# A change to a kernel

A Trainium2 kernel in raw Bass. Each change is traced through the code before it is run; then its result is given, and at the end why.

## The inputs

From the reference program:

~~~python
kernel_name = 'mk_gnn_resnorm_d1_gnn_r8_0db782'
_drawn_inputs = setup_inputs
def setup_inputs(seed: int=0):
    np.random.seed(seed)
    _w = jnp.asarray
    def _rec_inputs():
        import jax
        import jax.numpy as jnp
        _gk = jax.random.key(seed)
        x = -0.0001006 + 1 * jax.random.normal(jax.random.fold_in(_gk, 1), (6250, 96), jnp.float32)
        src = jax.random.randint(jax.random.fold_in(_gk, 2), (100000,), 0, 6250, jnp.int32)
        dst = jax.random.randint(jax.random.fold_in(_gk, 3), (100000,), 0, 6250, jnp.int32)
        _o = jnp.argsort(dst, stable=True)
        src = src[_o]
        dst = dst[_o]
        edge_attr_96 = 5.93493e-05 + 1.00006 * jax.random.normal(jax.random.fold_in(_gk, 11), (100000, 96), jnp.float32)
        return (x, src, dst, edge_attr_96)
    x, src, dst, edge_attr_96 = _rec_inputs()
    def _L0_gnn_setup():
        import jax, jax.numpy as jnp
        import numpy as np
        N_NODES = 6250
        N_EDGES = 100000
        IN_DIM = 96
        NUM_HEADS = 8
        HEAD_DIM = IN_DIM // NUM_HEADS
        key = jax.random.key(seed)
        ks = jax.random.split(key, 11)
        s = 1.0 / np.sqrt(IN_DIM)
        return {'x': jax.random.normal(ks[0], (N_NODES, IN_DIM), dtype=jnp.float32), 'edge_index': jax.random.randint(ks[1], (2, N_EDGES), 0, N_NODES, dtype=jnp.int64), 'edge_attr': jax.random.normal(ks[2], (N_EDGES, IN_DIM), dtype=jnp.float32), 'Wq': jax.random.normal(ks[3], (IN_DIM, IN_DIM), dtype=jnp.float32) * s, 'bq': jax.random.normal(ks[4], (IN_DIM,), dtype=jnp.float32) * s, 'Wk': jax.random.normal(ks[5], (IN_DIM, IN_DIM), dtype=jnp.float32) * s, 'bk': jax.random.normal(ks[6], (IN_DIM,), dtype=jnp.float32) * s, 'We': jax.random.normal(ks[7], (IN_DIM, IN_DIM), dtype=jnp.float32) * s, 'be': jax.random.normal(ks[8], (IN_DIM,), dtype=jnp.float32) * s, 'Wv': jax.random.normal(ks[9], (IN_DIM, IN_DIM), dtype=jnp.float32) * s, 'bv': jax.random.normal(ks[10], (IN_DIM,), dtype=jnp.float32) * s}
    _L0_gnn_all = _L0_gnn_setup()
    _L0_gnn_in = {k: v for k, v in _L0_gnn_all.items() if k in ('Wq', 'bq', 'Wk', 'bk', 'We', 'be', 'Wv', 'bv')}
    del _L0_gnn_all
    return {'x': x, 'src': src, 'dst': dst, 'edge_attr_96': edge_attr_96, 'L0_gnn_Wq': _L0_gnn_in['Wq'], 'L0_gnn_bq': _L0_gnn_in['bq'], 'L0_gnn_Wk': _L0_gnn_in['Wk'], 'L0_gnn_bk': _L0_gnn_in['bk'], 'L0_gnn_We': _L0_gnn_in['We'], 'L0_gnn_be': _L0_gnn_in['be'], 'L0_gnn_Wv': _L0_gnn_in['Wv'], 'L0_gnn_bv': _L0_gnn_in['bv']}
def setup_inputs(seed=0):
    import zlib
    import numpy as np
    out = dict(_drawn_inputs(seed))
    spreads = {}
    factors = {}
    for name, (base, spread) in spreads.items():
        noise = np.random.default_rng([zlib.crc32(name.encode()), seed]).standard_normal(out[name].shape)
        drawn = base * np.exp(spread * noise) if base else spread * noise
        out[name] = jnp.asarray(drawn.astype(out[name].dtype))
    for name, factor in factors.items():
        out[name] = (out[name] * factor).astype(out[name].dtype)
    return out
~~~

## The kernel

This version passes the check below. Parts that the changes do not touch are left out, as marked.

~~~python
import concourse.bass as bass
from concourse import mybir
from contextlib import ExitStack
P = 128
N = 6250
E = 100000
D = 96
H = 8
HD = D // H
DA = D + 1
T = 8
GE = T * P
NB = 96
TAIL_TILES = (8, 4, 2)
NG = NB + len(TAIL_TILES)
NW = -(-N // P)
NR = (NW + 1) * P
ML = D + H
EPS_Z = 1e-6
EPS_LN = 1e-5
U = 8
TURNS = NB // U
XG = 4
KV_CHUNKS = (4, 6, 10, 10, 8, 6, 4, 2)
Q_CHUNKS = (10, 10, 10, 10, 5, 5)
OT = NW
QB = 5
QW = 42
QR = 3 * QW
RB = 5
NX = NR + RB * P - P
ZT = 9
T1 = T + 1
BATCH_STEPS = 14
CUT = 5
PK, PT0 = 1, 4
PE_EDGES = (T - PT0) * P
OH, OH_FIRST = 14, 12
XP_CHUNKS = 5
OH_SHARE = 7
BATCH_PLACES = {(0, 2): (0,), (0, 4): (1,), (1, 0): (2,), (1, 4): (3,), (2, 0): (4,), (2, 2): (5,), (2, 4): (6,),
                (3, 2): (7,), (3, 4): (8,), (4, 2): (9,), (4, 3): (10,), (4, 4): (11,), (4, 5): (12,), (5, 4): (13,)}
LAST_SUMS = (9, 20)
def chunked(sizes):
    return [(sum(sizes[:c]), size) for c, size in enumerate(sizes)]
def lap(r, k, ring):
    return (U // ring) * r + k // ring + 1
def gnn_program(nc, xT, ones, xrows, src, src_picked, dst_group, dst_tile, eaT, w_node, w_edge, out):
    f32, bf16, i32 = mybir.dt.float32, mybir.dt.bfloat16, mybir.dt.int32
    ALU, ACT, AX = mybir.AluOpType, mybir.ActivationFunctionType, mybir.AxisListType
    kv_table = nc.dram_tensor("kv_table", (NR, 2 * D), f32, kind="Internal").ap()
    q_table = nc.dram_tensor("q_table", (NR, 3 * D), bf16, kind="Internal").ap()
    rel_table = nc.dram_tensor("rel_table", (NG, GE), bf16, kind="Internal").ap()
    range_table = nc.dram_tensor("range_table", (NG, 5), f32, kind="Internal").ap()
    acc_table = nc.dram_tensor("acc_table", (NX, ML), f32, kind="Internal").ap()
    ctx = ExitStack()
    with ctx:
        def sb(name, shape, dt):
            return ctx.enter_context(nc.sbuf_tensor(name, shape, dt))
        def ps(name, shape, dt):
            return ctx.enter_context(nc.psum_tensor(name, shape, dt))
        sems = []
        def sem(name):
            sems.append(ctx.enter_context(nc.semaphore(name)))
            return sems[-1]
        wn = sb("wn", [DA, 3 * D], f32)
        we = sb("we", [DA, D], f32)
        xt = sb("xt", [P, NR], f32)
        kv = sb("kv", [P, U, T, 2 * D], f32)
        kv_stage = kv[:].rearrange("p s t f -> p (s t) f")[:, 0:NR // P]
        q_parts = sb("q_parts", [P, NR // P, 3, D], bf16)
        q_rest = sb("q_rest", [P, 2, QB, D], f32)
        zeros = sb("zeros", [P, ZT * ML], f32)
        xg = sb("xg", [P, XG, T, D], f32)
        identity = sb("identity", [P, P], f32)
        dstg = sb("dstg", [NG, GE], i32)
        dstp = sb("dstp", [P, NG * T], i32)
        dst_masked = sb("dst_masked", [NG, GE], f32)
        ranges = sb("ranges", [NG, 12], f32)
        ranges_all = sb("ranges_all", [P, NG, 5], f32)
        qbase_all = sb("qbase_all", [P, NG, 2], f32)
        qbase_int = sb("qbase_int", [P, 2 * NG], i32)
        third = sb("third", [P, 2], i32)
        query_id = sb("query_id", [P, 1], f32)
        steps = sb("steps", [P, NG], f32)
        spans = sb("spans", [P, TURNS], f32)
        cut_int = sb("cut_int", [P, TURNS], i32)
        checks = sb("checks", [P, 16], f32)
        base_all = sb("base_all", [P, NG], f32)
        base_int = sb("base_int", [P, NG], i32)
        left_int = sb("left_int", [P, 1], i32)
        window = sb("window", [P, 1], f32)
        rel_group = sb("rel_group", [NG, GE], bf16)
        rel_tile = sb("rel_tile", [P, NG * T1], bf16)
        node_id = sb("node_id", [P, 1], f32)
        node_row = sb("node_row", [P, P], f32)
        src_wide = sb("src_wide", [P, PE_EDGES], i32)
        src_short = sb("src_short", [P, PE_EDGES], mybir.dt.int16)
        node_of = sb("node_of", [P, NW], f32)
        onehot = xg[:].rearrange("p k t d -> p (k t d)").bitcast(bf16).rearrange("p (s e) -> p s e", e=PE_EDGES)
        x_nodes = xt[:, 0:NW * D].rearrange("p (t d) -> p t d", d=D)
        onehot_more = xt[:, NW * D:NW * D + (OH - OH_FIRST) * PE_EDGES // 2].bitcast(bf16).rearrange(
            "p (s e) -> p s e", e=PE_EDGES)
        x_edges = xt[0:DA, NR - PE_EDGES:NR]
        idx = sb("idx", [P, U, T], i32)
        ea = sb("ea", [DA, 2, GE], f32)
        rel = sb("rel", [P, 4, GE], bf16)
        qwin = sb("qwin", [P, 2, 2, D], bf16)
        pick = sb("pick", [P, 2, GE], bf16)
        place = sb("place", [P, 2, T1, P], f32)
        qk = sb("qk", [P, T, D], f32)
        qke = sb("qke", [P, T, D], f32)
        logit = sb("logit", [P, T * H], f32)
        clipped = sb("clipped", [P, 2, T * H], f32)
        msg = sb("msg", [P, 2, T, ML], f32)
        accs = sb("accs", [P, 4, ML], f32)
        hb = sb("hb", [P, RB, ML], f32)
        xb = sb("xb", [P, RB, D], f32)
        yb = sb("yb", [P, RB, D], f32)
        y2 = sb("y2", [P, RB, D], f32)
# ... lines 121 to 152 left out
        turned, turned_up, conv_mm, conv_up = sem("turned"), sem("turned_up"), sem("conv_mm"), sem("conv_up")
        kv_in = [sem(f"kv_in{i}") for i in range(U)]
        ea_in = [sem(f"ea_in{i}") for i in range(2)]
        rel_in = [sem(f"rel_in{i}") for i in range(4)]
        qwin_in = [sem(f"qwin_in{i}") for i in range(2)]
        evac_done, acc_out = sem("evac_done"), sem("acc_out")
        hb_in, xb_in, ob_out = sem("hb_in"), sem("xb_in"), sem("ob_out")
        batch_steps, squared, batch_root = sem("batch_steps"), sem("squared"), sem("batch_root")
        xlast_in, last_out, ob_free = sem("xlast_in"), sem("last_out"), sem("ob_free")
        e_done, q_done, sum_done = sem("e_done"), sem("q_done"), sem("sum_done")
        pick_done, place_done = sem("pick_done"), sem("place_done")
        qk_done, qke_done, logit_done = sem("qk_done"), sem("qke_done"), sem("logit_done")
        clip_done, msg_done = sem("clip_done"), sem("msg_done")
        exp_done, wt_done = sem("exp_done"), sem("wt_done")
        last_steps, last_log, last_root, last_fin = sem("last_steps"), sem("last_log"), sem("last_root"), sem("last_fin")
        log_done, fin_done = sem("log_done"), sem("fin_done")
        x_in, x_hi, x_rest, x_mid, x_parts = sem("x_in"), sem("x_hi"), sem("x_rest"), sem("x_mid"), sem("x_parts")
        src_in, src_cast, oh_made, oh_used = sem("src_in"), sem("src_cast"), sem("oh_made"), sem("oh_used")
        picked_up, pconv_mm, pconv_up = sem("picked_up"), sem("pconv_mm"), sem("pconv_up")
        gathers_begun, stores_begun = sem("gathers_begun"), sem("stores_begun")
        def tiles(at):
            return TAIL_TILES[at - NB] if at >= NB else T
        def onehot_of(t):
            return onehot[:, t % OH] if t % OH < OH_FIRST else onehot_more[:, t % OH - OH_FIRST]
        def onehots(k):
            return range(OH_SHARE * (k - 1), OH_SHARE * k)
        def engine_turns(eng, body):
            for at in range(2 * U):
                body(at // U, at % U, at)
            with eng.Fori(2, TURNS - 1) as r:
                for k in range(U):
                    body(r, k, 2 * U + k)
            for at in range(NB - U, NG + 1):
                body(at // U, at % U, at)
        def edge_pass(first):
            def pooled(at):
                if not first or at < 2 * U or at % U != PK:
                    return tiles(at)
                return PT0 if at < NB else 0
            def load_rel(eng, r, k):
                eng.dma_start(rel[:, k % 4], rel_table[bass.ds(U * r + k, 1), :].broadcast_to([P, GE])
                              ).then_inc(rel_in[k % 4], 16)
            def load_idx(eng, g):
                eng.dma_start(idx[:, g % U], src[g]).then_inc(idx_in[g % U], 16)
            def load_ea(eng, r, k):
                eng.dma_start(ea[0:D, k % 2], eaT[bass.ds(U * r + k, 1)].rearrange("o d e -> (o d) e")
                              ).then_inc(ea_in[k % 2], 16)
            def load_windows(eng, r, k):
                _, bases = nc.values_load_multi_w_load_instructions(
                    qbase_int[0:1, bass.ds(2 * U * r + 2 * k, 2)], engines=[eng.engine], min_val=0, max_val=NR - QW)
                for h in range(2):
                    eng.dma_start(qwin[0:QR, k % 2, h],
                                  q_table[bass.ds(bases[h], QW), :].rearrange("p (s d) -> (p s) d", s=3)
                                  ).then_inc(qwin_in[k % 2], 16)
            with nc.Block() as block:
                @block.sync
                def _(sp):
                    if first:
                        sp.dma_start(wn[:], w_node).then_inc(w_in, 16)
                        for c, (tile, size) in enumerate(chunked(KV_CHUNKS)):
                            cols = slice(tile * P, (tile + size) * P)
                            sp.dma_start(xt[0:D, cols], xT[:, cols]).then_inc(xt_in[c], 16)
                            if c == 0:
                                sp.dma_start(xt[D:DA, :], ones).then_inc(ones_in, 16)
                            if c == 1:
                                sp.dma_start(dstg[:], dst_group).then_inc(dst_in, 16)
                                sp.dma_start(dstp[:], dst_tile).then_inc(dst_in, 16)
                        sp.dma_start(we[:], w_edge).then_inc(we_in, 16)
                        for s in range(2):
                            sp.dma_start(ea[D:DA, s], ones[:, 0:GE]).then_inc(we_in, 16)
                        for c, (tile, size) in enumerate(chunked(KV_CHUNKS)):
                            sp.wait_ge(kv_up, (tile + size) // 2)
                            sp.dma_start(kv_table[tile * P:(tile + size) * P, :].rearrange("(p t) f -> p t f", p=P),
                                         kv_stage[:, tile:tile + size]).then_inc(kv_out, 16)
                            if c == 0:
# ... lines 228 to 236 left out
                    def first_loads():
                        sp.wait_ge(rel_out, 16)
                        for g in range(3):
                            load_rel(sp, 0, g)
                        for g in range(2):
                            load_ea(sp, 0, g)
                    if first:
# ... lines 244 to 250 left out
                        sp.wait_ge(q_out, 16 * len(Q_CHUNKS))
                    else:
                        first_loads()
                    for g in range(2):
# ... lines 255 to 261 left out
                    def base_of(g):
                        return sp.value_load(base_int[0:1, bass.ds(g, 1)], min_val=0, max_val=NR - P)
                    def batch_out(r):
                        base = sp.value_load(cut_int[0:1, bass.ds(r - 1, 1)], min_val=0, max_val=NR - P)
                        sp.wait_ge(fin_done, r)
                        sp.dma_start(out[bass.ds(base, RB * P), :].rearrange("(p t) d -> p (t d)", p=P),
                                     ob[:].rearrange("p t d -> p (t d)")).then_inc(ob_out, 16)
                    def windows(r, k, at):
                        if at >= NB:
                            return
                        g = U * r + k
                        if first and at == 0:
                            sp.wait_ge(conv_mm, T // 2 * XG)
                            sp.dma_start(x_nodes.rearrange("p t d -> p (t d)"),
                                         xrows[0:NW * P, :].rearrange("(p t) d -> p (t d)", p=P)).then_inc(x_in, 16)
                        if first and k == 3 and at + U < NB:
                            if at >= U:
                                sp.wait_ge(src_cast, r)
                                sp.sem_inc(stores_begun, 1)
                            sp.dma_start(src_wide[:], src_picked[bass.ds(r + 1, 1), :].broadcast_to([P, PE_EDGES])
                                         ).then_inc(src_in, 16)
                        base = base_of(g)
                        if at >= 1:
                            sp.wait_ge(acc_out, 16 * g)
                            sp.sem_inc(stores_begun, 1)
                        if first and k == CUT + 1:
                            sp.wait_ge(hb_in, 16 * (r + 1))
                            sp.sem_inc(stores_begun, 1)
                        sp.wait_ge(evac_done, g + 1)
                        sp.dma_start(acc_table[bass.ds(base, P), :], accs[:, k % 4]).then_inc(acc_out, 16)
                        if first and k == CUT + 1 and at >= U:
                            batch_out(r)
                            sp.wait_ge(ob_out, 16 * r)
                            sp.sem_inc(ob_free, 1)
                        if first and k == CUT:
                            base = sp.value_load(cut_int[0:1, bass.ds(r, 1)], min_val=0, max_val=NR - P)
                            if at >= U:
                                sp.wait_ge(batch_steps, BATCH_STEPS * r - BATCH_STEPS + 4)
                                sp.sem_inc(stores_begun, 1)
                            sp.dma_start(xb[:].rearrange("p t d -> p (t d)"),
                                         xrows[bass.ds(base, RB * P), :].rearrange("(p t) d -> p (t d)", p=P)
                                         ).then_inc(xb_in, 16)
                            sp.wait_ge(acc_out, 16 * (g + 1))
                            sp.dma_start(hb[:].rearrange("p t f -> p (t f)"),
                                         acc_table[bass.ds(base, RB * P), :].rearrange("(p t) f -> p (t f)", p=P)
                                         ).then_inc(hb_in, 16)
                    if first:
                        sp.sem_inc(ob_free, 1)
                    engine_turns(sp, windows)
                    bases = [base_of(NB - 2), base_of(NB - 1), base_of(NB)]
                    if first:
                        for n in range(3):
                            sp.dma_start(xlast[:, n], xrows[bass.ds(bases[n], P), :]).then_inc(xlast_in, 16)
                        batch_out(TURNS)
                        sp.wait_ge(ob_out, 16 * TURNS)
                        for n in range(2):
                            sp.wait_ge(last_fin, n + 1)
                            if n == 1:
                                sp.wait_ge(last_out, 16)
                            sp.dma_start(out[bass.ds(bases[n], P), :], outw[:, n]).then_inc(last_out, 16)
                        sp.wait_ge(last_out, 32)
                    sp.wait_ge(acc_out, 16 * NB)
                    if first:
                        sp.wait_ge(last_fin, 3)
                        sp.dma_start(out[bass.ds(bases[2], P), :], outw[:, 2]).then_inc(last_out, 16)
                    sp.wait_ge(evac_done, NB + 1)
                    sp.dma_start(acc_table[bass.ds(bases[2], P), :], accs[:, NB % 4]).then_inc(acc_out, 16)
                    sp.wait_ge(acc_out, 16 * (NB + 1))
                    if first:
                        sp.wait_ge(last_out, 48)
                @block.gpsimd
                def _(pool):
                    if first:
                        nc.gpsimd.iota(node_id[:], pattern=[[0, 1]], base=0, channel_multiplier=1,
                                       allow_small_or_imprecise_dtypes=True).then_inc(ids_made, 1)
                        nc.gpsimd.iota(node_row[:], pattern=[[1, P]], base=0, channel_multiplier=0,
                                       allow_small_or_imprecise_dtypes=True).then_inc(ids_made, 1)
                        nc.gpsimd.iota(node_of[:], pattern=[[1, NW]], base=0, channel_multiplier=NW,
                                       allow_small_or_imprecise_dtypes=True).then_inc(ids_made, 1)
                    def gathers(r, k, at):
                        if at >= NG or pooled(at) == 0:
                            return
                        g = U * r + k
                        if at >= U:
                            pool.wait_ge(msg_done, g - U + 1)
                        if first and at == XG:
                            pool.wait_ge(kv_out, 16 * len(KV_CHUNKS))
                        pool.wait_ge(idx_in[k], 16 * (r + 1))
                        pool.sem_inc(gathers_begun, 1)
                        for t in range(pooled(at)):
                            sources = bass.IndirectOffsetOnAxis(ap=idx[:, k, t:t + 1], axis=0)
                            if first and at < XG:
                                pool.indirect_dma_start(xg[:, k, t], None, xrows, sources).then_inc(xg_in[k], 16)
                            else:
                                pool.indirect_dma_start(kv[:, k, t], None, kv_table, sources
                                                        ).then_inc(kv_in[k], 16)
                    engine_turns(pool, gathers)
                    for s in range(U):
                        groups = len(range(s, NG, U)) - (1 if first and s < XG else 0)
                        missing = (T - TAIL_TILES[s]) if s < len(TAIL_TILES) else 0
                        if first and s == PK:
                            missing = T * groups - T - PT0 * (TURNS - 2)
                        pool.wait_ge(kv_in[s], 16 * (T * groups - missing))
                    if first:
                        for s in range(XG):
                            pool.wait_ge(xg_in[s], 16 * T)
                    nc.gpsimd.dma_reset()
                @block.tensor
                def _(pe):
                    if first:
                        pe.wait_ge(w_in, 16)
                        pe.wait_ge(ones_in, 16)
                        for c, (tile, size) in enumerate(chunked(KV_CHUNKS)):
                            pe.wait_ge(xt_in[c], 16)
                            nodes = xt[0:DA, tile * P:(tile + size) * P].rearrange("d (p t) -> d t p", t=size)
                            for t in range(0, size, 2):
                                n = (tile + t) // 2
                                if n >= 4:
                                    pe.wait_ge(kv_up, n - 3)
                                for j in range(2):
                                    last = nc.tensor.matmul(kv_banks[n % 4][:, j * 2 * D:(j + 1) * 2 * D],
                                                            nodes[:, t + j], wn[:, 0:2 * D],
                                                            start=True, stop=True)
                                last.then_inc(kv_mm, 1)
                        pe.wait_ge(kv_up, NR // P // 2)
                        for tile, size in chunked(Q_CHUNKS):
                            nodes = xt[0:DA, tile * P:(tile + size) * P].rearrange("d (p t) -> d t p", t=size)
                            for t in range(0, size, QB):
                                n = (tile + t) // QB
                                if n >= 4:
                                    pe.wait_ge(q_r, n - 3)
                                for j in range(QB):
                                    last = nc.tensor.matmul(q_banks[n % 4][:, j * D:(j + 1) * D],
                                                            nodes[:, t + j], wn[:, 2 * D:3 * D],
                                                            start=True, stop=True)
                                last.then_inc(q_mm, 1)
                        pe.wait_ge(we_in, 48)
                        pe.wait_ge(q_r, NR // P // QB)
                    def to_edges_q(r, k, at):
                        g = U * r + k
                        pe.wait_ge(qwin_in[k % 2], 32 * lap(r, k, 2))
                        pe.wait_ge(pick_done, g + 1)
                        if at >= 1:
                            pe.wait_ge(qk_done, g)
                        for t in range(tiles(at)):
                            last = nc.tensor.matmul(
                                psQ[:, t % 2, t // 2 * D:(t // 2 + 1) * D],
                                pick[0:QR, k % 2, t * P:(t + 1) * P], qwin[0:QR, k % 2, t // (T // 2)],
                                start=True, stop=True)
                        last.then_inc(q_done, 1)
                    def to_edges_e(r, k, at):
                        g = U * r + k
                        pe.wait_ge(ea_in[k % 2], 16 * lap(r, k, 2))
                        if at >= 1:
                            pe.wait_ge(qke_done, g)
                        for t in range(tiles(at)):
                            last = nc.tensor.matmul(
                                psE[:, t % 2, t // 2 * D:(t // 2 + 1) * D],
                                ea[:, k % 2, t * P:(t + 1) * P], we[:], start=True, stop=True)
                        last.then_inc(e_done, 1)
                    def pick_nodes(r, k):
                        if k == 1:
                            pe.wait_ge(pconv_up, 2 * r - 1)
                        for t in onehots(k):
                            pe.wait_ge(oh_made, NW * r - NW + t + 1)
                            for s in range(3):
                                last = nc.tensor.matmul(ps_pick[0:D, 0:PE_EDGES], q_parts[:, t, s], onehot_of(t),
                                                        start=(t == 0 and s == 0), stop=(t == NW - 1 and s == 2))
                            last.then_inc(oh_used, 1)
                    def convert_picked(r, half):
                        if half == 0:
                            pe.wait_ge(picked_up, r - 1)
                        else:
                            pe.wait_ge(pconv_up, 2 * r - 2)
                        for j in range(2):
                            last = nc.tensor.matmul(ps_pick[:, j * 2 * D:(j + 1) * 2 * D],
                                                    x_edges[:, (2 * half + j) * P:(2 * half + j + 1) * P],
                                                    wn[:, 0:2 * D], start=True, stop=True)
                        last.then_inc(pconv_mm, 1)
# ... lines 441 to 505 left out
                def _(act):
# ... lines 507 to 522 left out
                        def leading(n):
                            act.wait_ge(q_mm, n + 1)
                            nc.scalar.activation(
                                q_parts[:, n * QB:(n + 1) * QB, 0],
                                q_banks[n % 4][:, 0:QB * D].rearrange("p (j f) -> p j f", j=QB), ACT.Copy,
                                scale=float(HD) ** -0.5).then_inc(q_hi, 1)
# ... lines 529 to 550 left out
                    def x_chunk(tensor, c):
                        each = -(-NW // XP_CHUNKS)
                        return tensor[:, c * each:min(c * each + each, NW)]
                    def leading_x(c):
                        if c == 0:
                            act.wait_ge(q_out, 16 * len(Q_CHUNKS))
                            act.wait_ge(x_in, 16)
                        nc.scalar.activation(x_chunk(q_parts, c)[:, :, 0], x_chunk(x_nodes, c), ACT.Copy
                                             ).then_inc(x_hi, 1)
                    def middle_x(c):
                        act.wait_ge(x_rest, c + 1)
                        nc.scalar.activation(x_chunk(q_parts, c)[:, :, 1], x_chunk(x_nodes, c), ACT.Copy
                                             ).then_inc(x_mid, 1)
                    def keep_picked(r, half, at):
                        act.wait_ge(pconv_mm, 2 * r - 3 + half)
                        t0 = (PT0 if at < NB else 0) + 2 * half
                        nc.scalar.activation(
                            kv[:, PK, t0:t0 + 2],
                            ps_pick[:, 0:4 * D].rearrange("p (j f) -> p j f", j=2), ACT.Copy).then_inc(pconv_up, 1)
                    def batch_square(r):
                        act.wait_ge(batch_steps, BATCH_STEPS * r - BATCH_STEPS + 7)
                        nc.scalar.activation(y2[:], yb[:], ACT.Square).then_inc(squared, 1)
                    def batch_rstd(r):
                        act.wait_ge(batch_steps, BATCH_STEPS * r - BATCH_STEPS + 9)
                        nc.scalar.activation(bst[:, 4], bst[:, 3], ACT.Ln).then_inc(log_done, 1)
                        act.wait_ge(log_done, r)
                        nc.scalar.activation(bst[:, 5], bst[:, 4], ACT.Exp, scale=-0.5).then_inc(batch_root, 1)
                    def last_rstd(n, count):
                        act.wait_ge(last_steps, LAST_SUMS[n])
                        held = slice(2 * n, 2 * n + count)
                        nc.scalar.activation(spread[:, 1, held], spread[:, 0, held], ACT.Ln).then_inc(last_log, 1)
                        act.wait_ge(last_log, n + 1)
                        nc.scalar.activation(spread[:, 2, held], spread[:, 1, held], ACT.Exp, scale=-0.5
                                             ).then_inc(last_root, 1)
                    def weights(r, k, at):
# ... lines 586 to 610 left out
                                batch_square(r)
                            if k == 4:
                                batch_rstd(r)
                        if at < NG:
                            act.wait_ge(clip_done, g + 1)
                            if at >= 1:
                                act.wait_ge(msg_done, g)
                            nt = tiles(at)
                            nc.scalar.activation(ps_wt[:, 0:nt * H], clipped[:, k % 2, 0:nt * H], ACT.Exp
                                                 ).then_inc(exp_done, 1)
                            if at >= 2:
                                act.wait_ge(sum_done, g - 1)
                            nc.scalar.activation(msg[:, k % 2, 0:nt, D:ML],
                                                 clipped[:, k % 2, 0:nt * H].rearrange("p (t h) -> p t h", t=nt),
                                                 ACT.Exp).then_inc(wt_done, 1)
                        if at + 3 < NG:
                            load_rel(act, r, k + 3)
                        if at + 2 < NG:
                            load_ea(act, r, k + 2)
                            load_windows(act, r, k + 2)
                        if at + U < NG and not (first and at < XG):
                            act.dma_start(idx[:, k], src[bass.ds(g + U, 1)].rearrange("o p t -> (o p) t")
                                          ).then_inc(idx_in[k], 16)
                    act.sem_inc(pconv_up, 1)
                    engine_turns(act, weights)
                    if first:
                        last_rstd(1, 1)
                    act.wait_ge(acc_out, 16 * (NB - 3))
                    act.wait_ge(sum_done, NG)
                    nc.scalar.activation(accs[:, NB % 4], psA[:, 0:ML], ACT.Copy).then_inc(evac_done, 1)
                @block.vector
                def _(dve):
                    chained = [0]
                    def link(ins):
                        chained[0] += 1
                        ins.then_inc(tables_chain, 1)
                        dve.wait_ge(tables_chain, chained[0])
                    if first:
# ... lines 649 to 667 left out
                        link(nc.vector.tensor_tensor(ranges[:, 1:2], ranges[:, 7:8], ranges[:, 0:1], ALU.subtract))
                        dve.sem_inc(range_up, 1)
                        dve.wait_ge(range_in, 16)
                        lows = ranges_all[:, :, 0]
                        cut_lows = lows[:, 0:NB].rearrange("p (r k) -> p r k", k=U)[:, :, CUT + 1]
                        nc.vector.tensor_tensor(steps[:, 0:NG - 1], lows[:, 1:NG], lows[:, 0:NG - 1], ALU.subtract)
                        nc.vector.tensor_tensor(spans[:, 0:TURNS - 1], cut_lows[:, 1:TURNS],
                                                cut_lows[:, 0:TURNS - 1], ALU.subtract)
                        link(nc.vector.tensor_tensor(spans[:, TURNS - 1:TURNS], cut_lows[:, 0:1], lows[:, 0:1],
                                                     ALU.subtract))
                        nc.vector.reduce_max(checks[:, 0:1], ranges_all[:, :, 1], AX.X)
# ... lines 679 to 702 left out
                        link(nc.vector.memset(steps[:, 0:1], 0.0))
                    else:
                        link(nc.vector.tensor_scalar(window[:], window[:], float(QW), None, ALU.add))
                        nc.vector.tensor_scalar(base_all[:], base_all[:], 0.0, window[:], ALU.mult, ALU.add)
# ... lines 707 to 729 left out
                        def remainder(n):
                            dve.wait_ge(q_hi, n + 1)
                            if n >= 2:
                                dve.wait_ge(q_up, n - 1)
                            nc.vector.scalar_tensor_tensor(
                                out=q_rest[:, n % 2],
                                in0=q_banks[n % 4][:, 0:QB * D].rearrange("p (j f) -> p j f", j=QB),
                                scalar=float(HD) ** -0.5, in1=q_parts[:, n * QB:(n + 1) * QB, 0],
                                op0=ALU.mult, op1=ALU.subtract).then_inc(q_r, 1)
# ... lines 739 to 746 left out
                    def make_pick(r, k, at):
                        g = U * r + k
                        dve.wait_ge(rel_in[k % 4], 16 * lap(r, k, 4))
                        if at >= 2:
                            dve.wait_ge(q_done, g - 1)
                        nc.vector.tensor_scalar(pick[0:QR, k % 2], rel[0:QR, k % 4], query_id[0:QR], None,
                                                ALU.is_equal).then_inc(pick_done, 1)
                    def make_place(r, k, at):
                        g = U * r + k
                        np_ = T1 if at <= NB else tiles(at)
                        if at >= 2:
                            dve.wait_ge(sum_done, g - 1)
                        nc.vector.tensor_tensor(
                            place[:, k % 2, 0:np_], ps_ids.unsqueeze(1).broadcast_to([P, np_, P]),
                            rel_tile[:, bass.ds(g * T1, np_)].unsqueeze(2).broadcast_to([P, np_, P]),
                            ALU.is_equal).then_inc(place_done, 1)
                    def x_chunk(tensor, c):
                        each = -(-NW // XP_CHUNKS)
                        return tensor[:, c * each:min(c * each + each, NW)]
                    def rest_x(c):
                        dve.wait_ge(x_hi, c + 1)
                        nc.vector.tensor_tensor(x_chunk(x_nodes, c), x_chunk(x_nodes, c), x_chunk(q_parts, c)[:, :, 0],
                                                ALU.subtract).then_inc(x_rest, 1)
                    def last_x(c):
                        dve.wait_ge(x_mid, c + 1)
                        nc.vector.tensor_tensor(x_chunk(q_parts, c)[:, :, 2], x_chunk(x_nodes, c),
                                                x_chunk(q_parts, c)[:, :, 1], ALU.subtract).then_inc(x_parts, 1)
                    def make_onehots(r, k):
                        if k == 1:
                            dve.wait_ge(oh_used, NW * r - NW + 1)
                            dve.wait_ge(src_in, 16 * r)
                            nc.vector.tensor_copy(src_short[:], src_wide[:]).then_inc(src_cast, 1)
                            dve.wait_ge(src_cast, r)
                        for t in onehots(k):
                            if t >= OH:
                                dve.wait_ge(oh_used, NW * r - NW + t - OH + 2)
                            nc.vector.tensor_scalar(onehot_of(t), src_short[:], node_of[:, t:t + 1], None,
                                                    ALU.is_equal).then_inc(oh_made, 1)
                    def batch_step(n, r):
# ... lines 786 to 823 left out
                        if n < 13:
                            ins.then_inc(batch_steps, 1)
                        else:
                            dve.wait_ge(ob_free, r)
                            nc.vector.tensor_tensor(ob[:], yb[:], bst[:, 7].unsqueeze(2).broadcast_to([P, RB, D]),
                                                    ALU.mult).then_inc(fin_done, 1)
                            dve.sem_inc(batch_steps, 1)
                    last_count = [0]
                    def then_last(ins):
                        last_count[0] += 1
                        ins.then_inc(last_steps, 1)
                        dve.wait_ge(last_steps, last_count[0])
# ... lines 836 to 866 left out
                    def arithmetic(r, k, at):
                        if at == NG:
                            return
                        g = U * r + k
                        s = k % 2
                        nt = tiles(at)
                        def between(place):
                            if not first or not U <= at < NB:
                                return
                            for n in BATCH_PLACES.get((k, place), ()):
                                batch_step(n, r)
                        if first and at == NB:
                            for n in range(7, BATCH_STEPS):
                                batch_step(n, r)
                        if first and U <= at < NB and k >= 1:
                            make_onehots(r, k)
                        dve.wait_ge(q_done, g + 1)
                        if at >= 1:
                            dve.wait_ge(qke_done, g)
                        if first and at < XG:
                            dve.wait_ge(conv_up, T // 2 * (k + 1))
                        else:
                            fills = r if first and k < XG else r + 1
                            if first and k == PK and at >= 2 * U:
                                if at < NB:
                                    dve.wait_ge(kv_in[k], 16 * (PT0 * r + T - PT0))
                                dve.wait_ge(pconv_up, 2 * r - 1)
                            else:
                                dve.wait_ge(kv_in[k], 16 * (T * fills - (T - nt)))
                        by_bank = dict(b=2, t=nt // 2)
                        nc.vector.tensor_tensor(
                            qk[:, 0:nt].rearrange("p (t b) d -> p b t d", **by_bank),
                            psQ[:, :, 0:nt // 2 * D].rearrange("p b (t d) -> p b t d", d=D),
                            kv[:, k, 0:nt, 0:D].rearrange("p (t b) d -> p b t d", **by_bank),
                            ALU.mult).then_inc(qk_done, 1)
                        dve.wait_ge(e_done, g + 1)
                        if at >= 1:
                            dve.wait_ge(logit_done, g)
                        dve.wait_ge(qk_done, g + 1)
                        nc.vector.tensor_tensor(
                            qke[:, 0:nt].rearrange("p (t b) d -> p b t d", **by_bank),
# ... lines 908 to 929 left out
                        nc.vector.tensor_tensor(
                            msg[:, s, 0:nt, 0:D].rearrange("p t (h d) -> p t h d", h=H),
                            kv[:, k, 0:nt, D:2 * D].rearrange("p t (h d) -> p t h d", h=H),
                            ps_wt[:, 0:nt * H].rearrange("p (t h) -> p t h", t=nt).unsqueeze(3)
                            .broadcast_to([P, nt, H, HD]), ALU.mult).then_inc(msg_done, 1)
# ... lines 935 to 958 left out
        def next_pass():
            nc.all_engine_barrier(sems_to_clear=range(sems[0].num, sems[-1].num + 1))
        def all_outputs():
            hsum = q_parts[:].rearrange("p t s d -> p (t s d)").bitcast(f32)[:, 0:OT * ML]
            hsum = hsum.rearrange("p (t f) -> p t f", t=OT)
            rows = kv[:].rearrange("p s t f -> p (s t f)")
            xr = rows[:, 0:OT * D].rearrange("p (t f) -> p t f", t=OT)
            y = xt[:, 0:OT * D].rearrange("p (t f) -> p t f", t=OT)
            y2 = rows[:, OT * D:2 * OT * D].rearrange("p (t f) -> p t f", t=OT)
            rzs = rows[:, 2 * OT * D:2 * OT * D + OT * H].rearrange("p (t h) -> p t h", t=OT)
            st = dst_stats
            with nc.Block() as block:
                @block.sync
                def _(sp):
                    sp.dma_start(hsum, acc_table[0:NW * P, :].rearrange("(p t) f -> p t f", p=P)).then_inc(w_in, 16)
                    sp.dma_start(xr, xrows[0:NW * P, :].rearrange("(p t) f -> p t f", p=P)).then_inc(we_in, 16)
                    sp.wait_ge(fin_done, 1)
                    sp.dma_start(out[0:NW * P, :].rearrange("(p t) f -> p t f", p=P), y).then_inc(kv_out, 16)
                    sp.wait_ge(kv_out, 16)
                @block.scalar
                def _(act):
                    act.wait_ge(log_done, 1)
                    nc.scalar.activation(y2, y, ACT.Square).then_inc(last_root, 1)
                    act.wait_ge(log_done, 2)
                    nc.scalar.activation(st[:, 3], st[:, 2], ACT.Sqrt).then_inc(last_root, 1)
# ... lines 984 to 986 left out
                    def link(ins):
                        chained[0] += 1
                        ins.then_inc(tables_chain, 1)
                        dve.wait_ge(tables_chain, chained[0])
# ... lines 991 to 1011 left out
        edge_pass(True)
        left = nc.values_load(left_int[0:1, 0:1], min_val=0, max_val=1)
        with nc.If(left > 0):
            next_pass()
# ... lines 1016 to 1019 left out
def kernel(x, src, dst, edge_attr_96, L0_gnn_Wq, L0_gnn_bq, L0_gnn_Wk, L0_gnn_bk, L0_gnn_We, L0_gnn_be,
           L0_gnn_Wv, L0_gnn_bv):
    import numpy as np
    import concourse.bacc as bacc
    from concourse.bass_utils import run_bass_kernel_spmd
    x, src, dst, ea = (np.asarray(a) for a in (x, src, dst, edge_attr_96))
    wq, bq, wk, bk, we, be, wv, bv = (np.asarray(a) for a in (
        L0_gnn_Wq, L0_gnn_bq, L0_gnn_Wk, L0_gnn_bk, L0_gnn_We, L0_gnn_be, L0_gnn_Wv, L0_gnn_bv))
    xT = np.zeros((D, NR), x.dtype)
    xT[:, :N] = x.T
    xrows = np.zeros((NX, D), x.dtype)
    xrows[:N] = x
    src_pad = np.zeros((NG, GE), src.dtype)
    dst_pad = np.full((NG, GE), N, dst.dtype)
    ea_pad = np.zeros((NG, GE, D), ea.dtype)
    first_edge = 0
    for g in range(NG):
        held = min((TAIL_TILES[g - NB] if g >= NB else T) * P, E - first_edge)
        src_pad[g, :held] = src[first_edge:first_edge + held]
        dst_pad[g, :held] = dst[first_edge:first_edge + held]
        ea_pad[g, :held] = ea[first_edge:first_edge + held]
        first_edge += held
    src_picked = np.zeros((TURNS, PE_EDGES), src.dtype)
    for r in range(TURNS):
        g = U * (r + 1) + PK
        src_picked[r] = src_pad[g, :PE_EDGES] if g >= NB else src_pad[g, PT0 * P:]
    arrays = {
        "xT": xT,
        "ones": np.ones((1, NR), x.dtype),
        "xrows": xrows,
        "src": np.ascontiguousarray(src_pad.reshape(NG, T, P).transpose(0, 2, 1)),
        "src_picked": src_picked,
        "dst_group": dst_pad,
        "dst_tile": np.ascontiguousarray(dst_pad.reshape(NG * T, P).T),
        "eaT": np.ascontiguousarray(ea_pad.transpose(0, 2, 1)),
        "w_node": np.concatenate([np.concatenate([wk, wv, wq], 1), np.concatenate([bk, bv, bq])[None]], 0),
        "w_edge": np.concatenate([we, be[None]], 0),
    }
    nc = bacc.Bacc("TRN2", target_bir_lowering=False, num_devices=1)
    args = [nc.dram_tensor(n, a.shape, mybir.dt.from_np(a.dtype), kind="ExternalInput").ap()
            for n, a in arrays.items()]
    out = nc.dram_tensor("out", (NX, D), mybir.dt.float32, kind="ExternalOutput").ap()
    gnn_program(nc, *args, out)
    r = run_bass_kernel_spmd(nc, [arrays], core_ids=[0])
    return r.results[0]["out"][:N]
~~~

## The check

Each version is built for the chip and then run in the instruction-level simulator with its race detector on. The run must end, and the outputs must be finite and agree with the reference within bounds. A version can fail by a data race, a semaphore race, a deadlock, NaN or inf, wrong values, a read of memory that it has not written, or a refusal by the build. The simulator fills memory that was never written with NaN and refuses most reads of bytes that still belong to an earlier tile.

## Change 1, to the kernel above

~~~diff
--- before.py
+++ after.py
@@ -38,6 +38,8 @@
 OH, OH_FIRST = 14, 12
 XP_CHUNKS = 5
 OH_SHARE = 7
+RT = 3
+SP_ROWS, ACT_ROWS = 12, 44
 BATCH_PLACES = {(0, 2): (0,), (0, 4): (1,), (1, 0): (2,), (1, 4): (3,), (2, 0): (4,), (2, 2): (5,), (2, 4): (6,),
                 (3, 2): (7,), (3, 4): (8,), (4, 2): (9,), (4, 3): (10,), (4, 4): (11,), (4, 5): (12,), (5, 4): (13,)}
 LAST_SUMS = (9, 20)
@@ -45,7 +47,7 @@
     return [(sum(sizes[:c]), size) for c, size in enumerate(sizes)]
 def lap(r, k, ring):
     return (U // ring) * r + k // ring + 1
-def gnn_program(nc, xT, ones, xrows, src, src_picked, dst_group, dst_tile, eaT, w_node, w_edge, out):
+def gnn_program(nc, xT, ones, xrows, src, src_picked, src_rows, dst_group, dst_tile, eaT, w_node, w_edge, out):
     f32, bf16, i32 = mybir.dt.float32, mybir.dt.bfloat16, mybir.dt.int32
     ALU, ACT, AX = mybir.AluOpType, mybir.ActivationFunctionType, mybir.AxisListType
     kv_table = nc.dram_tensor("kv_table", (NR, 2 * D), f32, kind="Internal").ap()
@@ -102,6 +104,7 @@
         onehot_more = xt[:, NW * D:NW * D + (OH - OH_FIRST) * PE_EDGES // 2].bitcast(bf16).rearrange(
             "p (s e) -> p s e", e=PE_EDGES)
         x_edges = xt[0:DA, NR - PE_EDGES:NR]
+        row_idx = sb("row_idx", [1, 2, P], i32)
         idx = sb("idx", [P, U, T], i32)
         ea = sb("ea", [DA, 2, GE], f32)
         rel = sb("rel", [P, 4, GE], bf16)
@@ -166,6 +169,8 @@
         exp_done, wt_done = sem("exp_done"), sem("wt_done")
         last_steps, last_log, last_root, last_fin = sem("last_steps"), sem("last_log"), sem("last_root"), sem("last_fin")
         log_done, fin_done = sem("log_done"), sem("fin_done")
+        rows_begun = sem("rows_begun")
+        row_idx_in, row_in = sem("row_idx_in"), [sem("row_in_sp"), sem("row_in_act")]
         x_in, x_hi, x_rest, x_mid, x_parts = sem("x_in"), sem("x_hi"), sem("x_rest"), sem("x_mid"), sem("x_parts")
         src_in, src_cast, oh_made, oh_used = sem("src_in"), sem("src_cast"), sem("oh_made"), sem("oh_used")
         picked_up, pconv_mm, pconv_up = sem("picked_up"), sem("pconv_mm"), sem("pconv_up")
@@ -186,9 +191,17 @@
                 body(at // U, at % U, at)
         def edge_pass(first):
             def pooled(at):
-                if not first or at < 2 * U or at % U != PK:
+                if not first or at < U or at % U != PK:
                     return tiles(at)
-                return PT0 if at < NB else 0
+                if at < 2 * U:
+                    return T - 1
+                return PT0 - 1 if at < NB else 0
+            def load_rows(eng, r, first_row, rows, landed):
+                _, nodes = nc.values_load_multi_w_load_instructions(
+                    row_idx[0:1, 0, first_row:first_row + rows], engines=[eng.engine], min_val=0, max_val=NR - 1)
+                for n in range(rows):
+                    p = first_row + n
+                    eng.dma_start(kv[p:p + 1, PK, RT], kv_table[bass.ds(nodes[n], 1), :]).then_inc(landed, 16)
             def load_rel(eng, r, k):
                 eng.dma_start(rel[:, k % 4], rel_table[bass.ds(U * r + k, 1), :].broadcast_to([P, GE])
                               ).then_inc(rel_in[k % 4], 16)
@@ -280,6 +293,11 @@
                                 sp.sem_inc(stores_begun, 1)
                             sp.dma_start(src_wide[:], src_picked[bass.ds(r + 1, 1), :].broadcast_to([P, PE_EDGES])
                                          ).then_inc(src_in, 16)
+                        if first and k == 0 and at + U < NB:
+                            if at >= U:
+                                sp.wait_ge(row_in[1], 16 * ACT_ROWS * r)
+                                sp.sem_inc(stores_begun, 1)
+                            sp.dma_start(row_idx[0:1, 0], src_rows[bass.ds(r, 1), :]).then_inc(row_idx_in, 16)
                         base = base_of(g)
                         if at >= 1:
                             sp.wait_ge(acc_out, 16 * g)
@@ -289,6 +307,11 @@
                             sp.sem_inc(stores_begun, 1)
                         sp.wait_ge(evac_done, g + 1)
                         sp.dma_start(acc_table[bass.ds(base, P), :], accs[:, k % 4]).then_inc(acc_out, 16)
+                        if first and k >= 1 and at + U < NB:
+                            if k == 1:
+                                sp.wait_ge(row_idx_in, 16 * (r + 1))
+                                sp.sem_inc(stores_begun, 1)
+                            load_rows(sp, r, SP_ROWS * (k - 1), SP_ROWS, row_in[0])
                         if first and k == CUT + 1 and at >= U:
                             batch_out(r)
                             sp.wait_ge(ob_out, 16 * r)
@@ -348,7 +371,7 @@
                             pool.wait_ge(kv_out, 16 * len(KV_CHUNKS))
                         pool.wait_ge(idx_in[k], 16 * (r + 1))
                         pool.sem_inc(gathers_begun, 1)
-                        for t in range(pooled(at)):
+                        for t in [t for t in range(tiles(at)) if (t != RT if pooled(at) == T - 1 else t < pooled(at))]:
                             sources = bass.IndirectOffsetOnAxis(ap=idx[:, k, t:t + 1], axis=0)
                             if first and at < XG:
                                 pool.indirect_dma_start(xg[:, k, t], None, xrows, sources).then_inc(xg_in[k], 16)
@@ -360,7 +383,7 @@
                         groups = len(range(s, NG, U)) - (1 if first and s < XG else 0)
                         missing = (T - TAIL_TILES[s]) if s < len(TAIL_TILES) else 0
                         if first and s == PK:
-                            missing = T * groups - T - PT0 * (TURNS - 2)
+                            missing = T * groups - (T - 1) - (PT0 - 1) * (TURNS - 2)
                         pool.wait_ge(kv_in[s], 16 * (T * groups - missing))
                     if first:
                         for s in range(XG):
@@ -623,6 +646,12 @@
                             nc.scalar.activation(msg[:, k % 2, 0:nt, D:ML],
                                                  clipped[:, k % 2, 0:nt * H].rearrange("p (t h) -> p t h", t=nt),
                                                  ACT.Exp).then_inc(wt_done, 1)
+                        if first and k >= 2 and at + U < NB:
+                            if k == 2:
+                                act.wait_ge(row_idx_in, 16 * (r + 1))
+                                act.sem_inc(rows_begun, 1)
+                            shares = [ACT_ROWS * j // 6 for j in range(7)]
+                            load_rows(act, r, 7 * SP_ROWS + shares[k - 2], shares[k - 1] - shares[k - 2], row_in[1])
                         if at + 3 < NG:
                             load_rel(act, r, k + 3)
                         if at + 2 < NG:
@@ -887,9 +916,14 @@
                             dve.wait_ge(conv_up, T // 2 * (k + 1))
                         else:
                             fills = r if first and k < XG else r + 1
-                            if first and k == PK and at >= 2 * U:
+                            if first and k == PK and U <= at < NB:
+                                dve.wait_ge(row_in[0], 16 * 7 * SP_ROWS * r)
+                                dve.wait_ge(row_in[1], 16 * ACT_ROWS * r)
+                            if first and k == PK and U <= at < 2 * U:
+                                dve.wait_ge(kv_in[k], 16 * (T - 1))
+                            elif first and k == PK and at >= 2 * U:
                                 if at < NB:
-                                    dve.wait_ge(kv_in[k], 16 * (PT0 * r + T - PT0))
+                                    dve.wait_ge(kv_in[k], 16 * ((PT0 - 1) * r + T - PT0))
                                 dve.wait_ge(pconv_up, 2 * r - 1)
                             else:
                                 dve.wait_ge(kv_in[k], 16 * (T * fills - (T - nt)))
@@ -1049,6 +1083,7 @@
         "xrows": xrows,
         "src": np.ascontiguousarray(src_pad.reshape(NG, T, P).transpose(0, 2, 1)),
         "src_picked": src_picked,
+        "src_rows": np.ascontiguousarray(src_pad[U + PK:NB:U, RT * P:(RT + 1) * P]),
         "dst_group": dst_pad,
         "dst_tile": np.ascontiguousarray(dst_pad.reshape(NG * T, P).T),
         "eaT": np.ascontiguousarray(ea_pad.transpose(0, 2, 1)),
~~~

### Trace

1. Hunks in order.
 - Constants `RT = 3`, `SP_ROWS, ACT_ROWS = 12, 44`; argument `src_rows`.
 - SBUF `row_idx` [1, 2, 128] i32; semaphores `rows_begun`, `row_idx_in`, `row_in[0]`, `row_in[1]`.
 - `pooled` returns 7 at group 9 and 3 at groups 17 to 89; new `load_rows`.
 - SP loads `row_idx` at k 0 and 12 rows per k at 1 to 7.
 - Pool's tile list and closing `kv_in` count change.
 - ACT loads rows at k 2 to 7.
 - DVE waits on `row_in` and on new `kv_in` counts.
 - Host array `src_rows`.

2. Is the row table the right size? `src_pad[U + PK:NB:U, ...]` takes groups 9, 17, ..., 89, which is 11 rows. The guard `at + U < NB` holds for turns 0, 1 and the loop's 2 to 10, and fails from `at` 88 on. So r is 0 to 10, all in bounds, and row r is group 8(r+1)+1. Columns 384 to 511 are tile 3, and column p goes to `kv[p:p + 1, PK, RT]`, the same edge that `idx[p, 1, 3]` would name.

3. Do the shares cover 128 partitions? SP takes 12·(k-1) for k 1 to 7, rows 0 to 83. ACT's `shares` are 0, 7, 14, 22, 29, 36, 44, starting at 84, rows 84 to 127. There is no gap or overlap. Per turn, `row_in[0]` gains 16·84 = 1344 and `row_in[1]` gains 16·44 = 704, exactly what DVE multiplies by r.

4. Are all eight tiles of slot 1 filled? At group 9, `pooled` is 7, and the list `t != RT` gives seven gathers; rows give tile 3. At 17 to 89 Pool gathers tiles 0, 1, 2, rows give 3, and `keep_picked` gives 4 to 7. At 97 `pooled` is 0 and `keep_picked` writes tiles 0 to 3; no rows are loaded for it. No other group has `pooled(at) == T - 1`, since the tails are 8, 4, 2.

5. Do the `kv_in[1]` counts hold? Group 9 waits 16·7. Group 17 (r = 2) waits 16·(3·2+4) = 16·10 = 7+3 tiles. Group 89 (r = 11) waits 16·37 = 7+30 tiles. Pool's end has groups = 13-1 = 12 and missing = 96-7-30 = 59, again 37. Every wait equals the total issued by then, because Pool's next gather into the slot follows `msg_done`.

6. Can a row land while slot 1 is still read? For SP at k = 1, `load_rows` follows `sp.wait_ge(evac_done, g + 1)` with g = 8r+1. The evacuated sums consume that group's `msg`, whose writer is the slot's last reader. For ACT at k = 2, the body has just passed `act.wait_ge(msg_done, g)` with g = 8r+2, so group 8r+1's message is made. Both later k's follow in program order. In turn 0, slot 1 holds converted data, read by the same DVE instructions.

7. Are the row reads by DVE covered? `dve.wait_ge(row_in[0], 16 * 7 * SP_ROWS * r)` and the `row_in[1]` wait demand the full total. SP's next row DMA needs evacuation of the group that is waiting, and ACT's needs its message, so no later increment can fill the count. The Trainium skill (DMA page) states that only the full 16 per DMA means the data landed; these are full totals.

8. Is `row_idx` safe to reload? The ACT reads of turn r-1 precede its row DMAs, and SP waits `row_in[1]` at 704·r before reloading. SP's own reads are register loads whose values its earlier DMAs already used, on the sequencer that issues the reload. Readers wait `row_idx_in` at 16(r+1), SP at k 1 and ACT at k 2, and the next load comes only after those reads. Only plane 0 is used, so unwritten plane 1 is never read.

9. Could the new waits close a cycle? DVE at group 8r+9 now needs SP through group 8r+7, hence evacuation of 8r+7. That needs its sum and ACT to reach the evacuation. The visible chain asks for messages up to 8r+7, finished on DVE two groups earlier; `to_edges_q` for 8r+9 needs `qk_done` only of 8r+8. `make_onehots` stands before the row waits, so PE's picks for that turn are not held. ACT's wait for `row_idx_in` at 8r+2 needs SP past evacuation of 8r-1. The place of the evacuation and of the sums is partly left out (weights, products), so a lag of one or two groups closes this; the loop bound `NG + 1` suggests a lag of that size.

10. SP's wait on `row_in[1]` at group 8r+8 follows evacuation of 8r+7, while ACT issued its last share in body 8r+7. Nothing that share needs depends on SP's turn r+1. The k 6 rows precede `batch_out`, and `fin_done` does not wait on them.

11. Is `kv_table` written before SP and ACT read it? Pool waits `kv_out` at group 4 for itself. SP's first row DMA follows evacuation of group 1, and group 1's `kv` came from convert, whose destination overlaps `kv_stage` tiles 8 to 15. Those bytes are read by the `kv_out` stores, so convert has to follow them. That wait is in left-out lines, so this edge is not shown directly.

12. Legality: each row DMA is [1, 192] f32 to [1, 192] f32 on SP or ACT, a plain HWDGE copy with no cast. Node values are below 6250, under `max_val=NR - 1`. Up to twelve node registers are live on SP, besides the loop counter; the Trainium skill does not say the builder's limit. The largest semaphore value is 1344·11 = 14784. `row_idx` adds 1 KiB per partition; printed tiles come to roughly 199 KiB and some allocations are left out, so the total cannot be formed.

13. Weighing: no fault follows from the printed lines. The riskiest new access is the early row load into slot 1, closed by `sp.wait_ge(evac_done, g + 1)` and `act.wait_ge(msg_done, g)`. Residual doubts are the unseen `kv_out` order, the evacuation lag, registers and space. The forecast is a pass.

Verdict before the run: it passes the check (chance of passing: 73 in 100).

### Result

The version passed the check.

## Why change 1 passed

A near version failed with a data race:

~~~text
RaceCondition: Single-core race (core 0)
WRITE(kv) without proper synchronization with prior op WRITE(kv) that updates kv_in1 to 64, but this WRITE only waited on kv_in1 >= 0. Both are SDMA packets (numbered per (queue, engine) ring, over the whole run, in the order their producers registered them): prior is packets on SWDGE queue 0 (qPoolDynamic) engines 0,1,2,3,4,5,6,7,8,9,10,11,12,13,14,15 (#75 on engine 0); current is packets on HWDGE queue of Activation (qActDynamicHW) engines 0 (#20 on engine 0): different DMA queues, and nothing but a waited semaphore orders packets across queues. Remedy: wait the earlier DMA's semaphore befor [cut]
[cut]
~~~

From that version to this one:

~~~diff
--- before.py
+++ after.py
@@ -170,4 +170,5 @@
         last_steps, last_log, last_root, last_fin = sem("last_steps"), sem("last_log"), sem("last_root"), sem("last_fin")
         log_done, fin_done = sem("log_done"), sem("fin_done")
+        rows_begun = sem("rows_begun")
         row_idx_in, row_in = sem("row_idx_in"), [sem("row_in_sp"), sem("row_in_act")]
         x_in, x_hi, x_rest, x_mid, x_parts = sem("x_in"), sem("x_hi"), sem("x_rest"), sem("x_mid"), sem("x_parts")
@@ -371,5 +372,5 @@
                         pool.wait_ge(idx_in[k], 16 * (r + 1))
                         pool.sem_inc(gathers_begun, 1)
-                        for t in [t for t in range(tiles(at)) if t < pooled(at) or (t > RT and pooled(at) == T - 1)]:
+                        for t in [t for t in range(tiles(at)) if (t != RT if pooled(at) == T - 1 else t < pooled(at))]:
                             sources = bass.IndirectOffsetOnAxis(ap=idx[:, k, t:t + 1], axis=0)
                             if first and at < XG:
@@ -649,4 +650,5 @@
                             if k == 2:
                                 act.wait_ge(row_idx_in, 16 * (r + 1))
+                                act.sem_inc(rows_begun, 1)
                             shares = [ACT_ROWS * j // 6 for j in range(7)]
                             load_rows(act, r, 7 * SP_ROWS + shares[k - 2], shares[k - 1] - shares[k - 2], row_in[1])
~~~

The tightest place is tile 3 of `kv` slot 1 at group 9. Two writers fill that slot on different DMA queues: Pool's gathers, and the row copies of `load_rows` into `kv[p:p + 1, PK, RT]`. The line that keeps them apart is `t != RT if pooled(at) == T - 1`: group 9 gathers tiles 0, 1, 2, 4, 5, 6 and 7, so the row copies write other bytes.

The near version used `t < pooled(at) or (t > RT and pooled(at) == T - 1)`. With `pooled(9)` equal to 7, tiles 0 to 6 pass the first test and tile 7 the second, so all eight are gathered, tile 3 included. The fourth gather, tile 3, takes `kv_in1` to 4 · 16 = 64, the value in the message. The ACT row copy writes the same bytes after waiting on `kv_in1 >= 0`, hence the race. The message states the deciding rule: across queues, only a waited semaphore orders packets. It names no tile; tile 3 follows from the 64.

Eight gathers would also have overrun the count of `dve.wait_ge(kv_in[k], 16 * (T - 1))`, so 112 could be reached before every gather had landed (not run).

The other two hunks only add and increment `rows_begun`; no printed line waits on it.

The trace in hindsight. The forecast was right. Step 4 decided it: "the list `t != RT` gives seven gathers; rows give tile 3", which is the exact separation that the near version lacked. Step 5's counts recount correctly: 112, 160, and 37 tiles at group 89 and at Pool's end. One clause of step 9 is too broad: at group 8r+9 only the seven one-hots of k 1 are made before the row waits, and those of k 2 to 7 follow them in DVE's order, so PE's later picks of that turn are held until the rows land. Step 13 named the reuse of slot 1 as the riskiest access; the near run shows the overlap with Pool's gathers was the closer danger, and step 4 had closed that. Steps 9 and 11 rested on left-out lines. Step 11's overlap, tiles 8 to 15, speaks only for the stores that read those tiles, not for the whole of `kv_table`. The pass settles its ordering doubt and the evacuation lag for the checker, not for the chip; registers and space are settled by the build.

To carry over. When one tile of a gathered slot moves to another DMA queue, list the tile indices each queue writes for the special group, and check that they are disjoint, cover the slot and match the semaphore count waited for.
